# A change to a kernel

A Trainium2 kernel in raw Bass. Each change is traced through the code before it is run; then its result is given, and at the end why.

## The inputs

From the reference program:

~~~python
kernel_name = 'mk_early_fusion_d1_tok_img1024_r4_a58a12'
~~~

The reference program's inputs, by name, type and shape:

~~~text
x: float32 [8, 3, 96, 96]
txt: float32 [8, 128, 256]
L0_tok_W: float32 [256, 768]
L0_tok_b: float32 [256]
L0_attn_w_q: float32 [16, 64, 256]
L0_attn_w_k: float32 [16, 64, 256]
L0_attn_w_v: float32 [16, 64, 256]
L0_attn_w_o: float32 [1024, 256]
L0_ffn_w_gate: float32 [1024, 256]
L0_ffn_w_up: float32 [1024, 256]
L0_ffn_w_down: float32 [256, 1024]
~~~

## The kernel

This version passes the check below. Parts that the changes do not touch are left out, as marked.

~~~python
from contextlib import ExitStack
import numpy as np
import concourse.bass as bass
from concourse import mybir
ALU = mybir.AluOpType
ACT = mybir.ActivationFunctionType
AX = mybir.AxisListType
F32 = mybir.dt.float32
F32R = mybir.dt.float32r
BF16 = mybir.dt.bfloat16
BATCH, CH, IMG = 8, 3, 96
PATCH = 16
GRID = IMG // PATCH
N_IMG = GRID * GRID
N_TXT = 128
T = N_IMG + N_TXT
DIM = 256
HEADS, DH = 16, 64
INNER = 1024
P = 128
UNIT = 2
UNITS = BATCH // UNIT
TILES = 3
UT = UNIT * T
IMG_ROWS = UNIT * N_IMG
ROWS = [IMG_ROWS, P, P]
PAIRS = HEADS // 2
STEPS = UNIT * PAIRS
C2 = DIM // P
EPS = 1e-5
MAGIC = 12582912.0
MASKED = -3.0e38
SCALE = DH ** -0.5
# ... lines 34 to 56 stand in the diff
    def __init__(self):
        self.n = 0
    def next(self):
        self.n += 1
        return self.n
# ... lines 62 to 67 left out
class Kept:
    def __init__(self, nc, ctx):
# ... lines 70 to 72 left out
        self.ident_b = sb("ident_b", [P, P], BF16)
        self.causal_b = sb("causal_b", [P, P], BF16)
        self.causal_img = sb("causal_img", [N_IMG, N_IMG], F32)
# ... lines 76 to 80 left out
        self.wqk_hi = sb("wqk_hi", [P, C2, 2 * HEADS * DH], F32R)
        self.wqk_lo = sb("wqk_lo", [P, C2, 2 * HEADS * DH], F32R)
        self.wv_hi = sb("wv_hi", [P, C2, HEADS * DH], F32R)
        self.wv_lo = sb("wv_lo", [P, C2, HEADS * DH], F32R)
        self.wo_hi = sb("wo_hi", [P, PAIRS, DIM], F32R)
        self.wo_lo = sb("wo_lo", [P, PAIRS, DIM], F32R)
        self.wgu_t = sb("wgu_t", [P, C2, 2 * INNER], BF16)
        self.wd_t = sb("wd_t", [P, INNER // P, DIM], BF16)
        self.w_mean = sb("w_mean", [P, 3], F32)
        self.late = sb("late", [P, 3 * 2048 + 1024], F32)
# ... lines 91 to 98 left out
def prepare(nc, data, kept):
    ctx = ExitStack()
    with ctx:
# ... lines 102 to 105 left out
        ident, ident_b, causal_b, causal_img = kept.ident, kept.ident_b, kept.causal_b, kept.causal_img
        h_all, half_power = kept.h_all, kept.half_power
        ln_stats, ln_mv, ln_rstd = kept.ln_stats, kept.ln_mv, kept.ln_rstd
        GROUPS = 2
        XROWS = BATCH * CH * GRID // GROUPS
# ... lines 111 to 113 left out
        x_t = sb("x_t", [P, 2, CH, BATCH, GRID, GRID], F32)
# ... lines 115 to 148 left out
        with nc.Block() as block:
# ... lines 150 to 164 left out
            def _(act):
# ... lines 166 to 172 left out
                nc.scalar.activation(x_perm[:, 0, :, :].rearrange("r w (a b) -> r a w b", b=PATCH), x_rows[:, 0, :].rearrange(
                    "r (a w b) -> r a w b", a=PATCH, b=PATCH), ACT.Copy).then_inc(x_ordered, 1)
                for n in range(3):
                    act.wait_ge(bank_full, number["tok", n] + 1)
                    nc.scalar.activation(v_tok(tok_t, n), bank_of("tok", n), ACT.Copy).then_inc(act_freed, 1)
                for w in range(1, GRID, 2):
                    act.wait_ge(bank_full, number["x", w] + 1)
                    nc.scalar.activation(x_t[:, 0, :, :, :, w], x_bank(w)[:, 0, :, :, :], ACT.Copy)
                    nc.scalar.activation(x_t[:, 1, :, :, :, w], x_bank(w)[:, 1, :, :, :], ACT.Copy).then_inc(act_freed, 1)
                for n in range(12):
                    act.wait_ge(bank_full, number["qkv", n] + 1)
                    hi, _ = qkv_parts(kept, n)
                    nc.scalar.activation(hi, bank_of("qkv", n), ACT.Copy).then_inc(hi_ready, 1)
# ... lines 186 to 200 left out
            def _(pe):
# ... lines 202 to 209 left out
                for n in range(3):
                    bank = claim("tok", n).rearrange("p (k e r) -> p k e r", k=2, e=2)
                    for k in range(2):
                        half, c = divmod(2 * n + k, CH)
# ... lines 214 to 219 left out
                for w in range(GRID):
                    bank = claim("x", w)[:, 0:2 * GROUPS * XROWS].rearrange("p (k g r) -> p k g r", k=2, g=GROUPS)
# ... lines 222 to 228 left out
                for kind, n, _ in jobs[number["embed", 0]:]:
                    if kind == "embed":
                        bank = claim(kind, n)
                        for k in range(CHUNKS):
                            half, c = divmod(k, CH)
# ... lines 234 to 237 left out
                    else:
                        m, rest = divmod(n, 4)
                        c, g = divmod(rest, 2)
                        bank = claim(kind, n).rearrange("p (r q) -> p r q", q=P)
# ... lines 242 to 246 left out
            def _(dve):
# ... lines 248 to 253 left out
                for w in range(0, GRID, 2):
                    dve.wait_ge(bank_full, number["x", w] + 1)
                    nc.vector.tensor_copy(x_t[:, 0, :, :, :, w], x_bank(w)[:, 0, :, :, :])
                    nc.vector.tensor_copy(x_t[:, 1, :, :, :, w], x_bank(w)[:, 1, :, :, :]).then_inc(dve_freed, 1)
                dve.wait_ge(bias_in, 32)
                nc.vector.tensor_tensor(bias[:, :], bias[:, :], pos_sb[:, :], ALU.add).then_inc(bias_ready, 1)
                def low_part(n):
                    dve.wait_ge(hi_ready, n + 1)
                    hi, lo = qkv_parts(kept, n)
                    nc.vector.tensor_tensor(lo, bank_of("qkv", n), hi.bitcast(F32), ALU.subtract).then_inc(dve_freed, 1)
# ... lines 264 to 294 left out
    def after(self, per_unit, k):
        value = START + self.offset * per_unit + k
        return value if self.register is None else value + self.register * per_unit
# ... lines 298 to 305 left out
def layers(nc, data, kept):
    ctx = ExitStack()
    with ctx:
# ... lines 309 to 314 left out
        ident, ident_b, causal_b, causal_img = kept.ident, kept.ident_b, kept.causal_b, kept.causal_img
# ... lines 316 to 325 left out
        NP, NQ, NT = 3, 3, 3
# ... lines 327 to 334 left out
        y_hi = sb("y_hi", [P, PAIRS, UT], F32R)
        y_lo = sb("y_lo", [P, PAIRS, UT], F32R)
# ... lines 337 to 346 left out
        taken = Count()
# ... lines 348 to 355 left out
        xq_b = late(TILES * DIM // 2).bitcast(BF16).rearrange("p (t k) -> p t k", t=TILES)
        xq_t = late(TILES * DIM // 2).bitcast(BF16).rearrange("p (t c r) -> p t c r", t=TILES, c=C2)
        hid_b = late(INNER // 2).bitcast(BF16)
        hid_t = late(INNER // 2).bitcast(BF16).rearrange("p (j r) -> p j r", r=P)
        N_PROBS, N_PT, N_PTN = NP * 2 * T, NT * 2 * P, NQ * 2 * N_TXT
        probs = kept.late[:, 0:N_PROBS].rearrange("p (b h k) -> p b h k", b=NP, h=2)
        pt_txt = kept.late[:, N_PROBS:N_PROBS + N_PT].rearrange("p (b k) -> p b k", b=NT)
        p_txt_n = kept.late[:, 2 * INNER:2 * INNER + N_PTN].rearrange("p (b h k) -> p b h k", b=NQ, h=2)
        pt_img = late(NT * T)[0:2 * N_IMG, :].rearrange("p (b k) -> p b k", b=NT)
        bank_a = psum("bank_a", [P, BANK])
        bank_d = psum("bank_d", [P, BANK])
        s_ps = psum("s_ps", [P, 2, BANK])
        pt_ps = psum("pt_ps", [P, 2, BANK])
        y_ps = psum("y_ps", [P, 2, BANK])
# ... lines 370 to 372 left out
        turn_ps = y_ps[:, 0, :].bitcast(BF16).rearrange("p (j r) -> p j r", r=P)
# ... lines 374 to 378 left out
        a_full, a_free, d_full, d_free = names("a_full a_free d_full d_free")
        s_full, max_ready, exp_done, inv_ready, p_ready = names("s_full max_ready exp_done inv_ready p_ready")
        pt_full, pt_copied, y_full, y_hi_ready, y_lo_ready = names("pt_full pt_copied y_full y_hi_ready y_lo_ready")
        img_max, img_shifted, img_exp, img_sum, img_inv, img_ready = names(
            "img_max img_shifted img_exp img_sum img_inv img_ready")
        st2_ready, mean2_ready, var2_ready, rstd2_ready, norm_chain, xq_ready = names(
            "st2_ready mean2_ready var2_ready rstd2_ready norm_chain xq_ready")
        xt2_full, xt2_ready, gate_full, relu_done, gate_ready = names("xt2_full xt2_ready gate_full relu_done gate_ready")
        up_full, hid_ready, hid_chain, hid_q_ready, hid_b_ready = names(
            "up_full hid_ready hid_chain hid_q_ready hid_b_ready")
        turn_full, turn_done, down_full, down_done = names("turn_full turn_done down_full down_done")
# ... lines 390 to 394 left out
        TXT = [slice(0, N_TXT), slice(N_IMG, T)]
        IMG_AT = [slice(N_TXT, T), slice(0, N_IMG)]
        TILE_COLS = [slice(N_TXT, N_TXT + IMG_ROWS), slice(0, N_TXT), slice(UT - N_TXT, UT)]
        def of_sample(s, part):
            return slice(s * T + part[s].start, s * T + part[s].stop)
        LAG_T, LAG = 3, 4
        UPS = 2 * TILES
        PLACE = {t: n for n, t in enumerate(TILE_ORDER)}
        PREP_BANKS = [s_ps[:, 0, :], s_ps[:, 1, :], y_ps[:, 0, :], y_ps[:, 1, :], s_ps[:, 0, :], s_ps[:, 1, :]]
# ... lines 404 to 406 left out
        def prepared(n):
            if n < 4:
                m, c = divmod(n, 2)
                return kept.wgu_t[:, c, m * INNER:(m + 1) * INNER]
            return kept.wd_t[:, (n - 4) * 4:(n - 3) * 4, :].rearrange("p j e -> p (j e)")
        with nc.Block() as block:
            @block.sync
            def _(sp):
                def move_values(n):
                    sp.wait_ge(a_free, START + n * A_JOBS + A_AT["v", 0])
                    sp.wait_ge(d_free, START + n * D_JOBS + D_AT["v", 0])
                    sp.wait_ge(y_full, START + n * STEPS)
                    sp.wait_ge(zeroed, 3)
                    for s in range(UNIT):
                        for e in range(2):
                            src = v_img[s * N_IMG:(s + 1) * N_IMG, :].rearrange("p (n e d) -> p n e d", e=2, d=DH)
                            sp.dma_start(v_bd[e * N_IMG:(e + 1) * N_IMG, s, :, e, :], src[:, :, e, :]).then_inc(v_bd_ready, 16)
                def store(n, t):
                    sp.wait_ge(down_done, START + n * TILES + PLACE[t] + 1)
                    rows = h_all[:, n * TILES + t, :]
                    if t == 0:
                        for s in range(UNIT):
                            sp.dma_start(data.out[n * UNIT + s, 0:N_IMG, :], rows[s * N_IMG:(s + 1) * N_IMG, :]).then_inc(stored, 16)
                    else:
                        sp.dma_start(data.out[n * UNIT + t - 1, N_IMG:T, :], rows).then_inc(stored, 16)
                sp.dma_start(wo_nat, data.w_o.rearrange("(r p) c -> p r c", p=P)).then_inc(wo_in, 16)
                sp.sem_inc(v_bd_ready, START)
# ... lines 434 to 443 stand in the diff
            def _(pool):
                def one_pass(unit, last):
                    if last:
                        pool.wait_ge(var2_ready, last.after(1, 1))
# ... lines 448 to 450 left out
                    def image_rows(b):
                        pool.wait_ge(img_inv, unit.after(4, b + 1))
                        nc.gpsimd.tensor_tensor(
                            p_img[:, b, :, :], p_img[:, b, :, :],
                            inv_img[:, b, :].unsqueeze(2).to_broadcast([N_IMG, 8, N_IMG]), ALU.mult).then_inc(img_ready, 1)
                    if not last:
                        pool.wait_ge(wo_hi_ready, 1)
                        nc.gpsimd.tensor_tensor(kept.wo_lo[:, :, :], wo_nat, kept.wo_hi[:, :, :].bitcast(F32),
                                                ALU.subtract).then_inc(wo_parted, 1)
                    for b in range(3):
                        image_rows(b)
                    for j in range(STEPS):
                        pool.wait_ge(inv_ready, unit.after(STEPS, j + 1))
                        pool.wait_ge(pt_full, unit.after(STEPS, max(j + 1 - NQ, 0)))
                        for dst, part in ((p_txt_n, TXT), (p_img_n, IMG_AT)):
                            cols = part[j // PAIRS]
                            ins = nc.gpsimd.tensor_tensor(
                                dst[:, j % NQ, :, :], probs[:, j % NP, :, cols],
                                row_inv[:, j % NP, :].unsqueeze(2).to_broadcast([P, 2, cols.stop - cols.start]), ALU.mult)
                        ins.then_inc(p_ready, 1)
# ... lines 471 to 480 left out
            @block.scalar
            def _(act):
                def one_pass(unit, last):
                    def ffn(kind, t, half):
# ... lines 485 to 494 stand in the diff
                            nc.scalar.activation(gate2[0:n, half, :], s_ps[0:n, 0, :], ACT.Relu).then_inc(relu_done, 1)
                            act.wait_ge(relu_done, last.after(UPS, k + 1))
                            nc.scalar.activation(gate2[0:n, half, :], gate2[0:n, half, :], ACT.Square).then_inc(gate_ready, 1)
                        elif kind == "turn":
                            act.wait_ge(turn_full, last.after(TILES, place + 1))
                            if place > 0:
                                act.wait_ge(down_full, last.after(TILES, place))
                            nc.scalar.activation(hid_t[:, :, 0:n], turn_ps[:, :, 0:n], ACT.Copy).then_inc(turn_done, 1)
                        elif kind == "cast":
                            act.wait_ge(hid_q_ready, last.after(TILES, place + 1))
                            if place > 0:
                                act.wait_ge(turn_full, last.after(TILES, place))
                            nc.scalar.activation(hid_b[0:n, :], hid[0:n, place % 2, :], ACT.Identity,
                                                 bias=magic_neg[0:n, :]).then_inc(hid_b_ready, 1)
                    def between(n):
                        for step in (FFN_PLAN.get(n, []) if last else []):
                            ffn(*step)
                        for step in (PREP_PLAN.get(n, []) if not last else []):
                            prep(*step)
# ... lines 514 to 520 stand in the diff
                            nc.scalar.activation(kept.wo_hi[:, :, :], wo_nat, ACT.Copy).then_inc(wo_hi_ready, 1)
                        elif kind == "abs":
                            act.wait_ge(kept.ffn_in[k], 16)
                            nc.scalar.activation(scratch[k], ffn_nat[:, k, :], ACT.Abs,
                                                 accum_out=abs_sum[:, k:k + 1]).then_inc(abs_ready, 1)
                        elif kind == "quant":
# ... lines 527 to 531 left out
                            nc.scalar.activation(ternary[k], ffn_nat[:, k, :], ACT.Identity, bias=magic_neg[:, :]).then_inc(quant_ready, 1)
                        elif kind == "turn" and k % 2:
                            act.wait_ge(prep_full, k + 1)
                            nc.scalar.activation(prepared(k), PREP_BANKS[k].bitcast(BF16), ACT.Copy).then_inc(prep_act, 1)
                    def img_exps(b):
# ... lines 537 to 542 stand in the diff
                            ins = nc.scalar.activation(
# ... lines 544 to 549 stand in the diff
                        return
                    for c in range(C2):
                        act.wait_ge(d_full, unit.after(D_JOBS, D_AT["x_t", c]))
                        nc.scalar.activation(xt_hi[:, c, :], pt_ps[:, c, 0:UT], ACT.Copy).then_inc(xt_hi_ready, 1)
                    for p in range(PAIRS):
                        act.wait_ge(a_full, unit.after(A_JOBS, A_AT["k", p]))
                        if p == 0:
                            act.wait_ge(s_full, unit.after(STEPS, 0))
                        bank = k_banks[p % 2]
# ... lines 559 to 565 stand in the diff
                            nc.scalar.activation(v_img[:, 0:BANK], bank_a[0:IMG_ROWS, :], ACT.Copy).then_inc(a_free, 1)
                        else:
                            act.wait_ge(y_full, unit.after(STEPS, 0))
                            if not last:
                                act.wait_ge(wo_parted, 1)
# ... lines 571 to 584 stand in the diff
            @block.tensor
            def _(pe):
                def products(out, left, right, first=0, stop=3 * C2):
                    terms = [(c, lh, rh) for c in range(stop // 3) for lh, rh in ((0, 0), (1, 0), (0, 1))]
                    for n, (c, lh, rh) in list(enumerate(terms))[first:]:
                        ins = nc.tensor.matmul(out, left(lh, c), right(rh, c), start=(n == 0), stop=(n == len(terms) - 1))
                    return ins
                x_halves, qk_halves, v_halves = (xt_hi, xt_lo), (kept.wqk_hi, kept.wqk_lo), (kept.wv_hi, kept.wv_lo)
                y_halves, wo_halves = (y_hi, y_lo), (kept.wo_hi, kept.wo_lo)
                def project(of, t, chunks):
# ... lines 595 to 601 stand in the diff
                    for p in chunks:
                        for lh, rh in ((0, 0), (1, 0), (0, 1)):
                            ins = nc.tensor.matmul(bank[0:n, 0:DIM], y_halves[lh][:, p, TILE_COLS[t]], wo_halves[rh][:, p, :],
                                                   start=(p == 0 and lh == rh), stop=(p == PAIRS - 1 and rh == 1))
                    if chunks.stop == PAIRS:
                        ins.then_inc(proj_full, 1)
                def one_pass(unit, last):
# ... lines 609 to 624 stand in the diff
                                for c in range(C2):
                                    ins = nc.tensor.matmul(s_ps[0:n, m, :], xq_t[:, t, c, 0:n], kept.wgu_t[:, c, at:at + BANK],
                                                           start=(c == 0), stop=(c == C2 - 1))
# ... lines 628 to 633 stand in the diff
                            ins.then_inc(turn_full, 1)
                        elif kind == "down":
                            pe.wait_ge(turn_done, last.after(TILES, place + 1))
                            pe.wait_ge(down_done, last.after(TILES, place))
                            for j in range(INNER // P):
                                ins = nc.tensor.matmul(down_ps[0:n, :], hid_t[:, j, 0:n], kept.wd_t[:, j, :],
                                                       start=(j == 0), stop=(j == INNER // P - 1))
                            ins.then_inc(down_full, 1)
                    def prep(kind, k):
                        if kind == "mean":
                            pe.wait_ge(abs_ready, 3)
                            pe.wait_ge(ones_ready, 1)
                            nc.tensor.matmul(y_ps[:, 1, 0:3], ones[:, :], abs_sum[:, :], start=True, stop=True).then_inc(mean_full, 1)
                        elif kind == "turn":
# ... lines 648 to 652 left out
                            bank = PREP_BANKS[k].bitcast(BF16).rearrange("p (r q) -> p r q", q=P)
                            for r in range(8):
# ... lines 655 to 659 left out
                                ins = nc.tensor.transpose(bank[:, r, :], src, ident_b[:, :])
                            ins.then_inc(prep_full, 1)
                    def between(n):
                        if unit and IMG_GAP <= n < IMG_GAP + 4:
                            image_scores(n - IMG_GAP)
                        for step in (FFN_PLAN.get(n, []) if last else []):
                            ffn(*step)
# ... lines 667 to 673 stand in the diff
                        project(last, 0, range(PAIRS // 2))
                    if unit:
                        pe.wait_ge(xh_ready, unit.after(TILES, TILES))
                        pe.wait_ge(pt_copied, unit.after(STEPS, 0))
                        for c in range(C2):
                            for t in range(TILES):
                                ins = nc.tensor.transpose(pt_ps[:, c, TILE_COLS[t]], xh[0:ROWS[t], t, c * P:(c + 1) * P],
                                                          ident[0:ROWS[t], 0:ROWS[t]])
                            ins.then_inc(d_full, 1)
                    if last:
                        project(last, 0, range(PAIRS // 2, PAIRS))
                    if not unit:
                        for n in range(GAPS):
                            between(n)
                        return
                    def taken(kind, job):
                        if kind == "a":
                            pe.wait_ge(a_free, unit.after(A_JOBS, A_AT[job] if job else 0))
                        else:
                            pe.wait_ge(d_free, unit.after(D_JOBS, D_AT[job]))
                    taken("d", ("x_t", C2 - 1))
                    if last:
                        pe.wait_ge(sum2_ready, last.after(TILES, 1))
                    taken("a", None)
                    for p in range(PAIRS):
                        if p >= 2:
                            taken("d", ("q", p - 2))
                        products(q_banks[p % 2][:, 0:UT], lambda h, c: qk_halves[h][:, c, p * P:(p + 1) * P],
                                 lambda h, c: x_halves[h][:, c, :]).then_inc(d_full, 1)
                        if p >= 2:
                            taken("a", ("k", p - 2))
                        at = HEADS * DH + p * P
                        products(k_banks[p % 2][:, 0:UT], lambda h, c: qk_halves[h][:, c, at:at + P],
                                 lambda h, c: x_halves[h][:, c, :]).then_inc(a_full, 1)
                        between(p)
                    def image_scores(b):
                        first = (b % 2) * 4
                        taken("a", ("k", first + 3))
                        taken("d", ("q", PAIRS - 1) if b < 2 else ("img", b - 2))
                        if b == 0 and not last:
                            pe.wait_ge(zeroed, 3)
                        s, bank = b // 2, pt_ps[:, b % 2, :]
                        for n in range(4):
                            ins = nc.tensor.matmul(
                                bank[0:N_IMG, n * IMG_ROWS:(n + 1) * IMG_ROWS], q_t[:, first + n, of_sample(s, IMG_AT)],
                                k_bd[:, first + n, :, of_sample(s, IMG_AT)], start=(n == 0), stop=True, skip_group_check=True)
                        ins.then_inc(d_full, 1)
                    def scores(j):
                        s, p = divmod(j, PAIRS)
                        if j == 0 and last:
                            pe.wait_ge(hid_ready, last.after(UPS, UPS))
                        if j == 0 and not last:
                            pe.wait_ge(prep_dve, 4)
                            pe.wait_ge(prep_act, 3)
                        pe.wait_ge(exp_done, unit.after(STEPS, max(j - 1, 0)))
                        out = s_ps[:, j % 2, 0:2 * T].rearrange("q (h k) -> q h k", h=2)
                        nc.tensor.matmul(out, q_t[:, p, of_sample(s, TXT)], k_bd[:, p, :, s * T:(s + 1) * T],
                                         start=True, stop=False, skip_group_check=True)
                        for h in range(2):
# ... lines 733 to 745 stand in the diff
                            taken("d", ("img", 2 + j))
                        pe.wait_ge(p_ready, unit.after(STEPS, j + 1))
                        pe.wait_ge(pt_copied, unit.after(STEPS, max(j - 1, 0)))
                        pe.wait_ge(img_ready, unit.after(4, j // 4 + 1))
                        bank = pt_ps[:, j % 2, :]
                        for h in range(2):
                            nc.tensor.transpose(bank[:, h * P:(h + 1) * P], p_txt_n[:, j % NQ, h, :], ident[:, :])
                        of_img = bank[0:2 * N_IMG, 2 * P:2 * P + T]
                        nc.tensor.transpose(of_img[:, IMG_AT[s]], p_img[:, j // 4, 2 * (j % 4):2 * (j % 4) + 2, :].rearrange(
                            "q h k -> q (h k)"), ident[0:N_IMG, 0:N_IMG])
                        nc.tensor.transpose(of_img[:, TXT[s]], p_img_n[:, j % NQ, :, :].rearrange(
                            "q h k -> q (h k)"), ident[:, :]).then_inc(pt_full, 1)
                    def values(j):
# ... lines 759 to 766 stand in the diff
                        pe.wait_ge(pt_copied, unit.after(STEPS, j + 1))
                        pe.wait_ge(y_lo_ready, unit.after(STEPS, max(j - 1, 0)))
                        out = y_ps[:, j % 2, :]
                        nc.tensor.matmul(out[:, 0:T], v_bd[:, s, p, :, :].rearrange("k e d -> k (e d)"), pt_img[:, j % NT, :],
                                         start=True, stop=False, skip_group_check=True)
                        for h in range(2):
                            ins = nc.tensor.matmul(out[h * DH:(h + 1) * DH, TXT[s]],
                                                   v_txt[:, s, (2 * p + h) * DH:(2 * p + h + 1) * DH],
# ... lines 775 to 789 stand in the diff
                for_passes(pe, one_pass)
            @block.vector
            def _(dve):
                def one_pass(unit, last):
                    chain = {norm_chain: Count(), hid_chain: Count()}
                    def link(ins, count, per_unit):
                        ins.then_inc(count, 1)
                        dve.wait_ge(count, last.after(per_unit, chain[count].next()))
                    def residual(of, t):
                        n = ROWS[t]
                        dve.wait_ge(proj_full, of.after(TILES, PLACE[t] + 1))
                        nc.vector.tensor_tensor(sum2[0:n, t, :], proj_banks[t][0:n, 0:DIM], h_all[0:n, of.tile(t), :],
                                                ALU.add).then_inc(sum2_ready, 1)
                        dve.wait_ge(sum2_ready, of.after(TILES, PLACE[t] + 1))
                        nc.vector.bn_stats(st2[0:n, t, :], sum2[0:n, t, :]).then_inc(st2_ready, 1)
                    def statistics():
# ... lines 806 to 808 left out
                        nc.vector.tensor_tensor(mv2[:, :, 1], mean_e, mean_o, ALU.subtract)
# ... lines 810 to 815 left out
                    def norm(t):
                        n = ROWS[t]
                        dve.wait_ge(rstd2_ready, last.after(1, 1))
                        am = amax[0:n, t, :]
                        link(nc.vector.tensor_scalar(x2[0:n, t, :], sum2[0:n, t, :], mv2[0:n, t, 0:1], rstd2[0:n, t:t + 1],
                                                     ALU.subtract, ALU.mult), norm_chain, NORM_LINKS)
# ... lines 822 to 828 left out
                        nc.vector.tensor_scalar(xq_b[0:n, t, :], x2[0:n, t, :], -MAGIC, 127.0, ALU.add, ALU.min).then_inc(xq_ready, 1)
# ... lines 830 to 832 left out
                    def ffn(kind, t, half):
                        n, place = ROWS[t], PLACE[t]
                        am, h = amax[0:n, t, :], hid[0:n, place % 2, :]
                        if kind == "up":
# ... lines 837 to 839 left out
                            dve.wait_ge(hid_b_ready, last.after(TILES, max(place - 1, 0)))
                            nc.vector.tensor_tensor(h[:, half * BANK:(half + 1) * BANK], s_ps[0:n, 1, :], gate2[0:n, half, :],
                                                    ALU.mult).then_inc(hid_ready, 1)
                        elif kind == "scale":
                            dve.wait_ge(hid_ready, last.after(UPS, 2 * place + 2))
# ... lines 845 to 850 left out
                        elif kind == "down":
                            dve.wait_ge(down_full, last.after(TILES, place + 1))
                            nc.vector.scalar_tensor_tensor(h_all[0:n, last.tile(t), :], down_ps[0:n, :], am[:, 6:7], sum2[0:n, t, :],
                                                           ALU.mult, ALU.add).then_inc(down_done, 1)
                    def prep(kind, k):
                        if kind == "turn":
# ... lines 857 to 860 left out
                        if kind == "quant":
# ... lines 862 to 869 left out
                        nc.vector.tensor_scalar(w_mean[:, :], y_ps[:, 1, 0:3], 1.0 / (INNER * DIM), EPS,
# ... lines 871 to 876 left out
                    def between(n):
                        if unit and IMG_GAP <= n < IMG_GAP + 4:
                            image_shift(n - IMG_GAP)
                        for t in (NORM_PLAN.get(n, []) if last else []):
                            norm(t)
                        for step in (FFN_PLAN.get(n, []) if last else []):
                            ffn(*step)
                        for step in (PREP_PLAN.get(n, []) if not last else []):
                            prep(*step)
# ... lines 886 to 894 stand in the diff
                            nc.vector.tensor_scalar(
                                xh[0:n, t, :], h_all[0:n, unit.tile(t), :], ln_mv[0:n, unit.tile(t), 0:1],
                                ln_rstd[0:n, bass.ds(unit.tile(t), 1)], ALU.subtract, ALU.mult).then_inc(xh_ready, 1)
                    if last:
                        residual(last, 2)
                    if not unit:
                        residual(last, 0)
                        statistics()
                        for n in range(GAPS):
                            between(n)
                        return
                    for c in range(C2):
                        dve.wait_ge(xt_hi_ready, unit.after(C2, c + 1))
                        nc.vector.tensor_tensor(xt_lo[:, c, :], pt_ps[:, c, 0:UT], xt_hi[:, c, :].bitcast(F32),
                                                ALU.subtract).then_inc(d_free, 1)
# ... lines 910 to 912 left out
                    def image_shift(b):
                        dve.wait_ge(d_full, unit.after(D_JOBS, D_AT["img", b]))
                        s_img = pt_ps[0:N_IMG, b % 2, 0:8 * N_IMG].rearrange("q (h k) -> q h k", h=8)
                        nc.vector.tensor_tensor(p_img[:, b, :, :], s_img,
                                                causal_img[:, :].unsqueeze(1).to_broadcast([N_IMG, 8, N_IMG]),
                                                ALU.add).then_inc(d_free, 1)
                        dve.wait_ge(d_free, unit.after(D_JOBS, D_AT["img", b]))
                        nc.vector.tensor_reduce(neg_img[:, b, :], p_img[:, b, :, :], AX.X, ALU.max, negate=True).then_inc(img_max, 1)
                        dve.wait_ge(img_max, unit.after(4, b + 1))
                        nc.vector.tensor_tensor(p_img[:, b, :, :], p_img[:, b, :, :],
                                                neg_img[:, b, :].unsqueeze(2).to_broadcast([N_IMG, 8, N_IMG]),
# ... lines 924 to 929 left out
                    def row_max(j):
                        dve.wait_ge(s_full, unit.after(STEPS, j + 1))
                        nc.vector.tensor_reduce(neg_max[:, j % NP, :], s_ps[:, j % 2, 0:2 * T].rearrange(
                            "q (h k) -> q h k", h=2), AX.X, ALU.max, negate=True).then_inc(max_ready, 1)
# ... lines 934 to 944 stand in the diff
                            dve.wait_ge(v_bd_ready, unit.after(64, 0))
                            nc.vector.tensor_copy(v_img[:, BANK:2 * BANK], bank_d[0:IMG_ROWS, :]).then_inc(d_free, 1)
                        else:
                            if not last:
# ... lines 949 to 971 stand in the diff
                nc.vector.memset(magic_neg[:, :], -MAGIC).then_inc(ones_ready, 1)
                for count in (d_free, xh_ready, sum2_ready, img_max, img_shifted, img_sum, img_inv, max_ready, inv_ready,
                              pt_copied, y_lo_ready, st2_ready, var2_ready, norm_chain, xq_ready, hid_ready, hid_chain,
                              hid_q_ready, down_done):
# ... lines 976 to 979 left out
def positions():
    half = DIM // 2
    powers = np.float32(2.0) * np.arange(half, dtype=np.float32) / np.float32(half)
    w = np.power(10000.0, powers.astype(np.float64)).astype(np.float32).astype(np.float64)
    return np.stack([np.sin(w), np.cos(w)], axis=1).reshape(1, DIM).astype(np.float32)
def kernel(**inputs):
# ... lines 986 to 992 left out
    out = nc.dram_tensor("out_dram", (BATCH, T, DIM), F32, kind="ExternalOutput").ap()
# ... lines 994 to 996 left out
~~~

## The check

Each version is built for the chip and then run in the instruction-level simulator with its race detector on. The run must end, and the outputs must be finite and agree with the reference within bounds. A version can fail by a data race, a semaphore race, a deadlock, NaN or inf, wrong values, a read of memory that it has not written, or a refusal by the build. The simulator fills memory that was never written with NaN and refuses most reads of bytes that still belong to an earlier tile.

## Change 1, to the kernel above

~~~diff
--- before.py
+++ after.py
@@ -34,23 +34,24 @@
 BANK = 512
 START = 1
 TILE_ORDER = (1, 2, 0)
-A_ORDER = [("k", p) for p in range(PAIRS)] + [("v", t) for t in TILE_ORDER]
+V_ORDER = (0, 1, 2)
+A_ORDER = [("k", p) for p in range(PAIRS)] + [("v", t) for t in V_ORDER]
 D_ORDER = ([("x_t", c) for c in range(C2)] + [("q", p) for p in range(PAIRS)]
-           + [("img", 0), ("v", TILE_ORDER[0]), ("img", 1), ("img", 2), ("v", TILE_ORDER[1]), ("img", 3), ("v", TILE_ORDER[2])])
+           + [("img", 0), ("v", V_ORDER[0]), ("img", 1), ("img", 2), ("v", V_ORDER[1]), ("img", 3), ("v", V_ORDER[2])])
 A_JOBS, D_JOBS = len(A_ORDER), len(D_ORDER)
 A_AT = {job: n + 1 for n, job in enumerate(A_ORDER)}
 D_AT = {job: n + 1 for n, job in enumerate(D_ORDER)}
 GAPS = PAIRS + 2 * TILES
 IMG_GAP = PAIRS
-EARLY = {GAPS - 3 + j: j for j in range(3)}
-FFN_PLAN = {3: [("x_t", 0, 0), ("up", 1, 0)], 4: [("up", 1, 1), ("scale", 1, 0)], 5: [("up", 2, 0), ("cast", 1, 0)],
-            6: [("up", 2, 1), ("scale", 2, 0), ("turn", 1, 0)], 7: [("up", 0, 0), ("cast", 2, 0), ("down", 1, 0)],
-            8: [("up", 0, 1), ("scale", 0, 0), ("turn", 2, 0)], 9: [("down", 2, 0), ("cast", 0, 0)], 10: [("turn", 0, 0)],
-            11: [("down", 0, 0)]}
+EARLY = {GAPS - 4 + j: j for j in range(4)}
+FFN_PLAN = {2: [("x_t", 1, 0)], 3: [("up", 1, 0), ("x_t", 2, 0)], 4: [("up", 1, 1), ("x_t", 0, 0)],
+            5: [("up", 2, 0), ("scale", 1, 0)], 6: [("up", 2, 1), ("cast", 1, 0)],
+            7: [("up", 0, 0), ("scale", 2, 0), ("turn", 1, 0)], 8: [("up", 0, 1), ("cast", 2, 0), ("scale", 0, 0), ("down", 1, 0)],
+            9: [("turn", 2, 0), ("cast", 0, 0)], 10: [("down", 2, 0)], 11: [("turn", 0, 0)], 12: [("down", 0, 0)]}
 NORM_PLAN = {0: [1], 1: [2], 2: [0]}
 PREP_PLAN = {0: [("wo", 0), ("abs", 0)], 1: [("abs", 1)], 2: [("abs", 2)], 3: [("mean", 0), ("quant", 0)],
-             5: [("quant", 1), ("turn", 0)], 6: [("turn", 1)], 7: [("quant", 2), ("turn", 2)], 8: [("turn", 3)],
-             9: [("turn", 4)], 10: [("turn", 5)]}
+             4: [("quant", 1)], 5: [("turn", 0)], 6: [("quant", 2), ("turn", 1)], 7: [("turn", 2), ("turn", 3)],
+             8: [("turn", 4)], 9: [("turn", 5)]}
 NORM_LINKS = 2 + 7 * TILES
 HID_LINKS = 4 * TILES
 class Count:
@@ -434,10 +435,10 @@
                 for n in range(UNITS + 1):
                     if n > 0:
                         store(n - 1, 1)
-                        store(n - 1, 2)
                     if n < UNITS:
                         move_values(n)
                     if n > 0:
+                        store(n - 1, 2)
                         store(n - 1, 0)
                 sp.wait_ge(stored, 16 * 4 * UNITS)
             @block.gpsimd
@@ -485,10 +486,8 @@
                         n, place = ROWS[t], PLACE[t]
                         k = 2 * place + half
                         if kind == "x_t":
-                            act.wait_ge(xt2_full, last.after(1, 1))
-                            for t in range(TILES):
-                                ins = nc.scalar.activation(xq_t[:, t, :, 0:ROWS[t]], turn_ps[:, C2 * t:C2 * (t + 1), 0:ROWS[t]], ACT.Copy)
-                            ins.then_inc(xt2_ready, 1)
+                            act.wait_ge(xt2_full, last.after(TILES, place + 1))
+                            nc.scalar.activation(xq_t[:, t, :, 0:n], turn_ps[:, C2 * t:C2 * (t + 1), 0:n], ACT.Copy).then_inc(xt2_ready, 1)
                         elif kind == "up":
                             act.wait_ge(gate_full, last.after(UPS, k + 1))
                             act.wait_ge(hid_ready, last.after(UPS, max(k - 1, 0)))
@@ -514,7 +513,7 @@
                         if unit and IMG_GAP < n <= IMG_GAP + 4:
                             img_exps(n - IMG_GAP - 1)
                         if unit and n in EARLY:
-                            exps(EARLY[n])
+                            attend(EARLY[n])
                     def prep(kind, k):
                         if kind == "wo":
                             act.wait_ge(wo_in, 16)
@@ -537,6 +536,8 @@
                         act.wait_ge(img_shifted, unit.after(4, b + 1))
                         nc.scalar.activation(p_img[:, b, :, :], p_img[:, b, :, :], ACT.Exp).then_inc(img_exp, 1)
                     def exps(j):
+                        if j == 0 and last:
+                            act.wait_ge(hid_b_ready, last.after(TILES, TILES))
                         act.wait_ge(max_ready, unit.after(STEPS, j + 1))
                         act.wait_ge(p_ready, unit.after(STEPS, max(j + 1 - NP, 0)))
                         for h in range(2):
@@ -544,6 +545,14 @@
                                 probs[:, j % NP, h, :], s_ps[:, j % 2, h * T:(h + 1) * T], ACT.Exp,
                                 bias=neg_max[:, j % NP, h:h + 1], accum_out=row_sum[:, j % NP, h:h + 1])
                         ins.then_inc(exp_done, 1)
+                    def attend(j):
+                        if j > LAG:
+                            k = j - LAG - 1
+                            s, p = divmod(k, PAIRS)
+                            act.wait_ge(y_full, unit.after(STEPS, k + 1))
+                            nc.scalar.activation(y_hi[:, p, s * T:(s + 1) * T], y_ps[:, k % 2, 0:T], ACT.Copy).then_inc(y_hi_ready, 1)
+                        if j < STEPS:
+                            exps(j)
                     if not unit:
                         for n in range(GAPS):
                             between(n)
@@ -559,7 +568,7 @@
                         nc.scalar.activation(k_bd[0:DH, p, 0, :], bank[0:DH, 0:UT], ACT.Copy)
                         nc.scalar.activation(k_bd[DH:P, p, 1, :], bank[DH:P, 0:UT], ACT.Copy).then_inc(a_free, 1)
                         between(p)
-                    for n, t in enumerate(TILE_ORDER):
+                    for n, t in enumerate(V_ORDER):
                         act.wait_ge(a_full, unit.after(A_JOBS, A_AT["v", t]))
                         if t == 0:
                             act.wait_ge(v_bd_ready, unit.after(64, 0))
@@ -571,14 +580,8 @@
                             nc.scalar.activation(v_txt[:, t - 1, 0:BANK], bank_a[:, :], ACT.Copy).then_inc(a_free, 1)
                         between(PAIRS + 2 * n)
                         between(PAIRS + 2 * n + 1)
-                    for j in range(len(EARLY), STEPS + LAG):
-                        if j < STEPS:
-                            exps(j)
-                        if j >= LAG:
-                            k = j - LAG
-                            s, p = divmod(k, PAIRS)
-                            act.wait_ge(y_full, unit.after(STEPS, k + 1))
-                            nc.scalar.activation(y_hi[:, p, s * T:(s + 1) * T], y_ps[:, k % 2, 0:T], ACT.Copy).then_inc(y_hi_ready, 1)
+                    for j in range(len(EARLY), STEPS + LAG + 1):
+                        attend(j)
                 for count in (a_free, xt_hi_ready, img_exp, exp_done, y_hi_ready, xt2_ready, relu_done, gate_ready, hid_b_ready, turn_done):
                     act.sem_inc(count, START)
                 for_passes(act, one_pass)
@@ -595,7 +598,7 @@
                     n, bank = ROWS[t], proj_banks[t]
                     if chunks.start == 0:
                         if t == 1:
-                            pe.wait_ge(d_free, of.after(D_JOBS, D_AT["v", 0]))
+                            pe.wait_ge(d_free, of.after(D_JOBS, D_JOBS))
                         else:
                             pe.wait_ge(exp_done, of.after(STEPS, STEPS))
                     pe.wait_ge(y_lo_ready, of.after(STEPS, chunks.stop if t == 1 else PAIRS + chunks.stop))
@@ -609,16 +612,14 @@
                     def ffn(kind, t, half):
                         n, place = ROWS[t], PLACE[t]
                         if kind == "x_t":
-                            pe.wait_ge(xq_ready, last.after(TILES, TILES))
-                            for t in range(TILES):
-                                for c in range(C2):
-                                    ins = nc.tensor.transpose(turn_ps[:, C2 * t + c, 0:ROWS[t]], xq_b[0:ROWS[t], t, c * P:(c + 1) * P],
-                                                              ident_b[0:ROWS[t], 0:ROWS[t]])
+                            pe.wait_ge(xq_ready, last.after(TILES, place + 1))
+                            pe.wait_ge(xt2_ready, last.after(TILES, place))
+                            for c in range(C2):
+                                ins = nc.tensor.transpose(turn_ps[:, C2 * t + c, 0:n], xq_b[0:n, t, c * P:(c + 1) * P], ident_b[0:n, 0:n])
                             ins.then_inc(xt2_full, 1)
                         elif kind == "up":
                             k = 2 * place + half
-                            if k == 0:
-                                pe.wait_ge(xt2_ready, last.after(1, 1))
+                            pe.wait_ge(xt2_ready, last.after(TILES, place + 1))
                             for m, free, full in ((0, relu_done, gate_full), (1, hid_ready, up_full)):
                                 pe.wait_ge(free, last.after(UPS, k))
                                 at = m * INNER + half * BANK
@@ -628,6 +629,8 @@
                                 ins.then_inc(full, 1)
                         elif kind == "turn":
                             pe.wait_ge(hid_b_ready, last.after(TILES, place + 1))
+                            if place == 0:
+                                pe.wait_ge(xt2_ready, last.after(TILES, TILES))
                             pe.wait_ge(turn_done, last.after(TILES, place))
                             for j in range(INNER // P):
                                 ins = nc.tensor.transpose(turn_ps[:, j, 0:n], hid_b[0:n, j * P:(j + 1) * P], ident_b[0:n, 0:n])
@@ -667,7 +670,7 @@
                         for step in (PREP_PLAN.get(n, []) if not last else []):
                             prep(*step)
                         if unit and n in EARLY:
-                            scores(EARLY[n])
+                            attend(EARLY[n])
                     if last:
                         project(last, 2, range(PAIRS - 1))
                         project(last, 2, range(PAIRS - 1, PAIRS))
@@ -733,13 +736,6 @@
                             ins = nc.tensor.matmul(out[:, h, TXT[s]], ident_b[:, :], causal_b[:, :],
                                                    start=False, stop=(h == 1), skip_group_check=True)
                         ins.then_inc(s_full, 1)
-                    for n, t in enumerate(TILE_ORDER):
-                        for half in range(2):
-                            kind, bank, full = (("a", bank_a, a_full), ("d", bank_d, d_full))[half]
-                            taken(kind, ("v", TILE_ORDER[n - 1]) if n > 0 else (("q" if half else "k"), PAIRS - 2))
-                            products(bank[0:ROWS[t], :], lambda h, c: x_halves[h][:, c, TILE_COLS[t]],
-                                     lambda h, c: v_halves[h][:, c, half * BANK:(half + 1) * BANK]).then_inc(full, 1)
-                            between(PAIRS + 2 * n + half)
                     def transposes(j):
                         s, p = divmod(j, PAIRS)
                         if j < 2:
@@ -759,8 +755,8 @@
                         s, p = divmod(j, PAIRS)
                         if j == 0:
                             pe.wait_ge(v_bd_ready, unit.after(64, 64))
-                            taken("a", ("v", 0))
-                            taken("d", ("v", 0))
+                            taken("a", A_ORDER[-1])
+                            taken("d", D_ORDER[-1])
                             if last:
                                 pe.wait_ge(turn_done, last.after(TILES, TILES))
                                 pe.wait_ge(down_done, last.after(TILES, TILES))
@@ -775,15 +771,24 @@
                                                    pt_txt[:, j % NT, h * P:(h + 1) * P],
                                                    start=False, stop=True, skip_group_check=True)
                         ins.then_inc(y_full, 1)
-                    for j in range(len(EARLY), STEPS + LAG):
+                    def attend(j):
                         if j < STEPS:
                             scores(j)
-                        if j < STEPS + LAG_T:
+                        if LAG_T <= j < STEPS + LAG_T:
                             transposes(j - LAG_T)
                         if j == STEPS + LAG_T - 1:
                             project(unit, 1, range(PAIRS // 2))
                         if j >= LAG:
                             values(j - LAG)
+                    for n, t in enumerate(V_ORDER):
+                        for half in range(2):
+                            kind, bank, full = (("a", bank_a, a_full), ("d", bank_d, d_full))[half]
+                            taken(kind, ("v", V_ORDER[n - 1]) if n > 0 else (("q" if half else "k"), PAIRS - 2))
+                            products(bank[0:ROWS[t], :], lambda h, c: x_halves[h][:, c, TILE_COLS[t]],
+                                     lambda h, c: v_halves[h][:, c, half * BANK:(half + 1) * BANK]).then_inc(full, 1)
+                            between(PAIRS + 2 * n + half)
+                    for j in range(len(EARLY), STEPS + LAG):
+                        attend(j)
                     project(unit, 1, range(PAIRS // 2, PAIRS))
                 for count in (a_full, d_full, proj_full, s_full, pt_full, y_full, xt2_full, gate_full, up_full, turn_full, down_full):
                     pe.sem_inc(count, START)
@@ -886,9 +891,7 @@
                         if unit and IMG_GAP + 2 <= n < IMG_GAP + 6:
                             image_sum(n - IMG_GAP - 2)
                         if unit and n in EARLY:
-                            row_max(EARLY[n])
-                            if EARLY[n] > 0:
-                                row_inverse(EARLY[n] - 1)
+                            attend(EARLY[n])
                     if unit:
                         for t in range(TILES):
                             n = ROWS[t]
@@ -934,11 +937,28 @@
                     def row_inverse(j):
                         dve.wait_ge(exp_done, unit.after(STEPS, j + 1))
                         nc.vector.reciprocal(row_inv[:, j % NP, :], row_sum[:, j % NP, :]).then_inc(inv_ready, 1)
+                    def attend(j):
+                        if j < STEPS:
+                            row_max(j)
+                        if 0 < j <= STEPS:
+                            row_inverse(j - 1)
+                        if LAG_T <= j < STEPS + LAG_T:
+                            k = j - LAG_T
+                            dve.wait_ge(pt_full, unit.after(STEPS, k + 1))
+                            dve.wait_ge(y_full, unit.after(STEPS, max(k + 1 - NT, 0)))
+                            nc.vector.tensor_copy(pt_txt[:, k % NT, :], pt_ps[:, k % 2, 0:2 * P])
+                            nc.vector.tensor_copy(pt_img[:, k % NT, :], pt_ps[0:2 * N_IMG, k % 2, 2 * P:2 * P + T]).then_inc(pt_copied, 1)
+                        if j > LAG:
+                            k = j - LAG - 1
+                            s, p = divmod(k, PAIRS)
+                            dve.wait_ge(y_hi_ready, unit.after(STEPS, k + 1))
+                            nc.vector.tensor_tensor(y_lo[:, p, s * T:(s + 1) * T], y_ps[:, k % 2, 0:T],
+                                                    y_hi[:, p, s * T:(s + 1) * T].bitcast(F32), ALU.subtract).then_inc(y_lo_ready, 1)
                     for p in range(PAIRS):
                         dve.wait_ge(d_full, unit.after(D_JOBS, D_AT["q", p]))
                         nc.vector.tensor_scalar(q_t[:, p, :], q_banks[p % 2][:, 0:UT], SCALE, None, ALU.mult).then_inc(d_free, 1)
                         between(p)
-                    for n, t in enumerate(TILE_ORDER):
+                    for n, t in enumerate(V_ORDER):
                         between(PAIRS + 2 * n)
                         dve.wait_ge(d_full, unit.after(D_JOBS, D_AT["v", t]))
                         if t == 0:
@@ -949,23 +969,8 @@
                                 dve.wait_ge(wo_parted, 1)
                             nc.vector.tensor_copy(v_txt[:, t - 1, BANK:2 * BANK], bank_d[:, :]).then_inc(d_free, 1)
                         between(PAIRS + 2 * n + 1)
-                    for j in range(len(EARLY), STEPS + LAG):
-                        if j < STEPS:
-                            row_max(j)
-                        if j < STEPS + 1:
-                            row_inverse(j - 1)
-                        if j < STEPS + LAG_T:
-                            k = j - LAG_T
-                            dve.wait_ge(pt_full, unit.after(STEPS, k + 1))
-                            dve.wait_ge(y_full, unit.after(STEPS, max(k + 1 - NT, 0)))
-                            nc.vector.tensor_copy(pt_txt[:, k % NT, :], pt_ps[:, k % 2, 0:2 * P])
-                            nc.vector.tensor_copy(pt_img[:, k % NT, :], pt_ps[0:2 * N_IMG, k % 2, 2 * P:2 * P + T]).then_inc(pt_copied, 1)
-                        if j >= LAG:
-                            k = j - LAG
-                            s, p = divmod(k, PAIRS)
-                            dve.wait_ge(y_hi_ready, unit.after(STEPS, k + 1))
-                            nc.vector.tensor_tensor(y_lo[:, p, s * T:(s + 1) * T], y_ps[:, k % 2, 0:T],
-                                                    y_hi[:, p, s * T:(s + 1) * T].bitcast(F32), ALU.subtract).then_inc(y_lo_ready, 1)
+                    for j in range(len(EARLY), STEPS + LAG + 1):
+                        attend(j)
                     residual(unit, 1)
                 nc.vector.memset(st2[64:P, 0, :], 0.0)
                 nc.vector.memset(ones[:, :], 1.0)
~~~

### Trace

1. Hunks in order.
- Constants: `V_ORDER = (0, 1, 2)` replaces the V order in `A_ORDER`/`D_ORDER`; `EARLY` is {10:0, 11:1, 12:2, 13:3}; FFN and prep plans are re-spaced.
- SP: `store(n-1, 2)` moves behind `move_values(n)`.
- ACT: `x_t` per tile (`turn_ps`, `xq_t`, `xt2_full`, `xt2_ready`); `attend`; a `hid_b_ready` wait before `exps(0)`; `y_hi` moves one trip later.
- PE: per-tile `x_t`, waits in `up`/`turn`, projection wait, end-of-V waits, `attend`, V loop moved down.
- DVE: `attend`, V order, `y_lo` one trip later.

2. D numbering. The values are x_t 1,2; q 3..10; img0 11, v0 12, img1 13, img2 14, v1 15, img3 16, v2 17. PE issues img0 in gap 8, v0, img1 in gap 9, img2 in gap 10, v1, img3 in gap 11, v2 before gap 13. DVE frees img0 in `between(8)`, v0, img1 in 9, img2 in 10, v1, img3 in 11, then v2 after gap 12. Both agree with the table. A gives k 1..8, v0 9, v1 10, v2 11, matching ACT.

3. Do consumers still wait for the last V tile? `values(0)` waits `taken("a", A_ORDER[-1])` = 11 and `taken("d", D_ORDER[-1])` = 17. Projection of tile 1 waits `D_JOBS` = 17. Within PE, n=1 waits v0 and n=2 waits v1 before overwriting `bank_a`/`bank_d`. That covers `v_txt` and both banks.

4. Moving v0 first puts the `v_img` writes ahead of the `y_full` and `wo_parted` waits. The readers of `v_img` are the `move_values` DMAs, and both writers wait `v_bd_ready` at `unit.after(64, 0)`: four DMAs of 16 per earlier unit, all landed. `wo_nat`'s address is not printed; its 2048 words match the size of `v_txt`, whose writers still wait `wo_parted`.

5. SP. `store(n-1, 1)` waits for `down_done` place 1, made by DVE in gap 8. `move_values(n)` then needs v0 freed (9 and 12), and also `y_full` at n*16, so old `v_bd` readers are finished. PE needs `v_bd_ready` 64 only at trip 4, after gap 13. Could SP block it? Gap 8's down does not need `v_bd`, so no cycle arises. The final n=UNITS stores tiles 1, 2, 0.

6. Per-tile `x_t`. For tiles 1,2,0 the places are 0,1,2. PE waits `xq_ready` place+1 and `xt2_ready` place; ACT waits `xt2_full` place+1 and increments `xt2_ready`. Three increments per pass match every printed `after(TILES, ...)`. `turn_ps` is one bank, `y_ps[:, 0, :]`; a transpose while ACT reads the previous tile would collide, and the Trainium skill's PSUM page says such accesses must be guarded by bank. The `xt2_ready` place wait guards it. Before place 0, PE's projections waited for `y_lo_ready` 16, so the old y reads are over. Slots 2t and 2t+1 reach 5 of 8. `turn` at place 0 waits `xt2_ready` 3 before reusing the bank.

7. FFN run.
- Gap 2: x_t 1. Gap 3: up(1,0), x_t 2. Gap 4: up(1,1), x_t 0. Norms 1,2,0 precede in gaps 0,1,2.
- Gap 5: up(2,0); DVE scale 1. Gap 6: up(2,1), ACT cast 1 with `hid_q_ready` 1.
- Gap 7: DVE up(0,0) rewrites `hid[:, 0]` after `hid_b_ready` 1, given by cast 1. PE turn 1 has `hid_b_ready` 1.
- Gap 8: ACT cast 2 waits `turn_full` 1, so `hid_b` was read. PE down 1 has `turn_done` 1; DVE scale 0 has `hid_ready` 6.
- Gap 9: ACT turn 2 waits `down_full` 1; cast 0 waits `turn_full` 2. Gap 10: down 2 with `down_done` 1. Gap 11: turn 0. Gap 12: down 0.
Each wait is met by an earlier gap or by an earlier engine in the same gap. The last unitless pass runs 14 gaps, so gap 12 is included.

8. Early attention overlays `hid`: `probs` occupies late words 0..983 and `pt_txt` 984..1751, while `hid` is probably at the front. Does `exps(0)` overwrite unread data? The new `act.wait_ge(hid_b_ready, last.after(TILES, TILES))` follows cast 0 in gap 9. `pt_txt` and `p_txt_n` writes descend from that exp through `inv_ready` and `p_ready`. In the first unit `scores(0)` waits `prep_dve` 4 and `prep_act` 3, after turn 5 in gap 9.

9. Gap 13, newly `attend(3)`. PE: `scores(3)` needs `exp_done` 2; `transposes(0)` needs d_free img2 = 14, `p_ready` 1, `img_ready` 1. Pool must do `image_rows(2)` before p_0: `img_inv` 3 comes from DVE gap 12, fed by ACT `img_exps(2)` in gap 11 and shift 2 in gap 10. `inv_ready` 1 comes from DVE `attend(1)`, gap 11. ACT `exps(3)` needs `p_ready` 1. DVE v2 was issued by PE before gap 13. No cycle.

10. Steady trip j=8. PE: scores 8 (exps 6), transposes 5 (p 5, copy 3), values 4 (copy 4, `y_lo` 2). ACT: `y_hi` 3, then exps 8. DVE: max 8, inverse 7, copy 5 (`y_full` 3), `y_lo` 3. Values 3 was in PE trip 7 and needed copy 3 from DVE trip 6, so the added delay is safe. Values 5 waits `y_lo` 3 before rewriting bank 1. Ends: PE trips 4..19 give values 0..15; ACT and DVE trips 4..20 give k 0..15; `row_inverse(15)` is at 16; projection of half of tile 1 is at 18.

11. Rings of three. `row_max(j)` rewrites `neg_max` after scores j, which waited exps j-2. `exps(j)` waits p j-3, covering `probs` and `row_sum`; copy k waits values k-3. These close through `exp_done`, `p_ready` and `y_full`.

12. Names. DVE and PE define `attend` before their V loops, and gaps 0..7 never call it; ACT defines it before any gap. `turn_ps` to `xq_t` shapes are [128, 2, n] both sides, a legal ACT read of PSUM. The PE `project` and `transposes` closures exist before the moved V loop.

13. Prep. Quant 2 now precedes turn 1 in gap 6 on ACT; previously ACT's `prep_full` 2 wait came first. If `ternary[2]` shares `ternary[0]`'s bytes, a wait in the omitted quant lines would be needed. Those lines and addresses are left out. Turns 2 and 3 share gap 7 but use different y banks; the mean bank was read in gap 3. `scores(0)` still follows all turns.

14. No printed line fails. The riskiest new access is `exps(0)` into `probs` over the `hid` space, closed by the `hid_b_ready` wait; the quant 2 move remains the unseen risk, as a data race. The forecast is a pass.

Verdict before the run: it passes the check (chance of passing: 79 in 100).

### Result

The version passed the check.

## Why change 1 passed

A near version failed with a data race:

~~~text
RaceCondition: Single-core race (core 0)
WRITE(late) without proper synchronization with prior op READ(late) which is Activation instruction #151, but this WRITE is only synchronized with Activation instructions through #149.
Prior Instruction I-980 : ACT Activation wait:S[turn_full]>=R[Activation_tmp_885] out=[dt.bfloat16@late_set+10752:[[14336, 72], [1, 1024]]] in=[dt.float32@late_set:[[7168, 72], [1, 1024]], dt.float32@magic_neg_set:[[1, 72], [1, 1]], 1, 0] func=ActivationFunctionType.Identity  update:S[hid_b_ready]++1
[cut]
~~~

From that version to this one:

~~~diff
--- before.py
+++ after.py
@@ -48,5 +48,5 @@
             5: [("up", 2, 0), ("scale", 1, 0)], 6: [("up", 2, 1), ("cast", 1, 0)],
             7: [("up", 0, 0), ("scale", 2, 0), ("turn", 1, 0)], 8: [("up", 0, 1), ("cast", 2, 0), ("scale", 0, 0), ("down", 1, 0)],
-            9: [("turn", 2, 0)], 10: [("down", 2, 0), ("cast", 0, 0)], 11: [("turn", 0, 0)], 12: [("down", 0, 0)]}
+            9: [("turn", 2, 0), ("cast", 0, 0)], 10: [("down", 2, 0)], 11: [("turn", 0, 0)], 12: [("down", 0, 0)]}
 NORM_PLAN = {0: [1], 1: [2], 2: [0]}
 PREP_PLAN = {0: [("wo", 0), ("abs", 0)], 1: [("abs", 1)], 2: [("abs", 2)], 3: [("mean", 0), ("quant", 0)],
@@ -537,4 +537,6 @@
                         nc.scalar.activation(p_img[:, b, :, :], p_img[:, b, :, :], ACT.Exp).then_inc(img_exp, 1)
                     def exps(j):
+                        if j == 0 and last:
+                            act.wait_ge(hid_b_ready, last.after(TILES, TILES))
                         act.wait_ge(max_ready, unit.after(STEPS, j + 1))
                         act.wait_ge(p_ready, unit.after(STEPS, max(j + 1 - NP, 0)))
~~~

The tightest place is `exps(0)`, which writes `probs` over bytes where `hid` lay. The message shows the last cast reading `late_set` from its start, 1024 words on 72 partitions. `probs` takes words 0 to 983 of the same tensor.

Before the change, `exps(0)` stood in gap 11 and ACT's tile 0 turn in gap 10. That turn waited for the third `turn_full`, which PE gave only after `hid_b_ready` reached its third count. So the cast was known to be complete. Now `EARLY` puts `exps(0)` in gap 10 and the tile 0 turn is in gap 11. With cast 0 in gap 10, as in the near version, and without the new line, the waits ahead of `exps(0)` prove only the second cast.

The near version had that gap. Its message names I-980, the cast reading `late`, as Activation #151, while the later write was synchronized only through #149. The writer is cut off; likely it is `exps(0)`. If so, issuing the cast earlier on the same queue did not satisfy the checker. `act.wait_ge(hid_b_ready, last.after(TILES, TILES))` closes it. Moving the cast to gap 9 likely shortens the wait. Either edit alone: not run.

On a chip. No chip run of this version is shown, and a pass in the simulator leaves that open.

The trace in hindsight. The forecast was right. Step 8 decided it: it asked whether `exps(0)` overwrites unread `hid` data and named the new wait. Its "probably at the front" was a guess, which the near message confirms.

Step 5, "`down_done` place 1": false; `PLACE[1]` is 0 and the awaited count is 1. Step 10, "ACT and DVE trips 4..20 give k 0..15": false; `j > LAG` gives trips 5 to 20. Neither touches the verdict.

Step 4 leaned on the unprinted address of `wo_nat`, and step 13 on left-out quant lines. The pass shows that the checker found no fault in either. Step 8 did not note that one old protection was the tile 0 turn in gap 10.

To carry over. When work that overwrites a shared region is moved earlier on an engine, check which wait formerly proved that the last reader was complete, even a reader on the same engine, and whether that wait still comes first.
